# A change to a kernel

A Trainium2 kernel in raw Bass. Each change is traced through the code before it is run; then its result is given, and at the end why.

## The inputs

From the reference program:

~~~python
kernel_name = 'mk_seq_postln_d2_jaxref_r4_781a82'
~~~

The reference program's inputs, by name, type and shape:

~~~text
L0_attn_x: float32 [8, 512, 256]
L0_attn_in_proj_w: float32 [1024, 256]
L0_attn_conv_w: float32 [512, 1, 4]
L0_attn_conv_b: float32 [512]
L0_attn_x_proj_w: float32 [257, 512]
L0_attn_dt_proj_w: float32 [512, 1]
L0_attn_dt_proj_b: float32 [512]
L0_attn_A_log: float32 [1, 128]
L0_attn_norm_w: float32 [512]
L0_attn_out_proj_w: float32 [256, 512]
L0_ffn_w1_w: float32 [1024, 256]
L0_ffn_w1_s: float32 [1024]
L0_ffn_w2_w: float32 [1024, 256]
L0_ffn_w2_s: float32 [1024]
L0_ffn_h1_w: float32 [1024, 1024]
L0_ffn_h1_s: float32 [1024]
L0_ffn_h2_w: float32 [1024, 1024]
L0_ffn_h2_s: float32 [1024]
L0_ffn_w3_w: float32 [256, 1024]
L0_ffn_w3_s: float32 [256]
L1_attn_w_qkv: float32 [768, 256]
L1_attn_w_swiglu: float32 [512, 256]
L1_attn_w_out: float32 [256, 256]
L1_ffn_gate_w: float32 [256, 8]
L1_ffn_fc_w: float32 [8, 256, 1024]
L1_ffn_proj_w: float32 [8, 1024, 256]
~~~

## The kernel

This version passes the check below. Parts that the changes do not touch are left out, as marked.

~~~python
from contextlib import ExitStack
import concourse.bass as bass
from concourse import mybir
import numpy as np
F32 = mybir.dt.float32
BF16 = mybir.dt.bfloat16
U32 = mybir.dt.uint32
ALU = mybir.AluOpType
ACT = mybir.ActivationFunctionType
P = 128
BATCH, SEQ, DIM = 8, 512, 256
INNER = 512
STATE = 128
TAPS = 4
HID = 1024
EXPERTS = 8
TT = SEQ // P
KD = DIM // P
KI = INNER // P
KH = HID // P
PARTS = 3
BLK = 32
BANK = 512
LN_EPS = 1e-5
RMS_EPS = 1.1920929e-07
FIRST = 1
def hold(eng, passed):
    eng.sem_inc(passed, 1)
def project_phase(nc, bank, d):
    with ExitStack() as ctx:
        def sb(name, shape, dt=F32):
            return ctx.enter_context(nc.sbuf_tensor(name, shape, dt))
        counts = []
        def sem(name):
            counts.append(ctx.enter_context(nc.semaphore(name)))
            return counts[-1]
        def dma_sem(name):
            return ctx.enter_context(nc.semaphore(name))
# ... lines 39 to 88 left out
        def _(sp):
            for q in counts:
                sp.sem_inc(q, FIRST)
            for dst, src in ((wx, "wxT"), (wbc, "wbcT"), (cw, "conv_w"), (cb, "conv_b"),
                             (dtw, "dt_w"), (dtb, "dt_b"), (ident, "ident")):
                sp.dma_start(dst[:], d[src]).then_inc(w_in, 16)
            with sp.Fori(0, BATCH // 2) as pair:
                for h in range(2):
                    s = pair * 2 + h
                    for c in range(2):
                        sp.wait_ge(bc_cp, FIRST + s * 2 + c + 1)
                        sp.dma_start(d["BC"][s * 2 + c], bc[:, c]).then_inc(bc_out, 16)
                    for i in range(TT):
                        n = s * TT + i
                        sp.wait_ge(hi_ok, FIRST + n * 2 + 2)
                        sp.wait_ge(mid_ok, FIRST + n * 2 + 2)
                        sp.wait_ge(lo_ok, FIRST + n * 2 + 2)
                        for v in range(2):
                            for c in range(PARTS):
                                sp.dma_start(d["STEP"][v, c, n],
                                             part[:, i % 2, v, c]).then_inc(part_out, 16)
                        if i == 0:
                            sp.wait_ge(bc_out, 16 * 2 * (s + 1))
                            sp.sem_inc(bc_free, 1)
                        sp.wait_ge(part_out, 16 * 2 * PARTS * (n + 1))
                        sp.sem_inc(part_free, 1)
        @block.gpsimd
        def _(pool):
            with pool.Fori(0, BATCH // 2) as pair:
                for h in range(2):
                    s = pair * 2 + h
                    pool.wait_ge(xi_ps, FIRST + s * KI)
                    pool.dma_start(xT[:, h], d["xT"][s]).then_inc(x_in, 16)
        @block.tensor
        def _(pe):
            pe.wait_ge(w_in, 16 * 7)
            with pe.Fori(0, BATCH // 2) as pair:
                for h in range(2):
                    s = pair * 2 + h
                    pe.wait_ge(x_in, 16 * (s + 1))
                    pe.wait_ge(val_ok, FIRST + s * 2 * TT)
                    for e in range(KI):
                        for k in range(KD):
                            mm = pe.matmul(bank[:, e], wx[:, k, e * P:(e + 1) * P], xT[:, h, k],
                                           start=(k == 0), stop=(k == KD - 1))
                        mm.then_inc(xi_ps, 1)
                    pe.wait_ge(xc_ok, FIRST + (s + 1) * KI)
                    pe.wait_ge(bc_cp, FIRST + s * 2)
                    for c in range(2):
                        for k in range(KI):
                            mm = pe.matmul(bank[:, 4 + c], wbc[:, k, 1 + c * STATE:1 + (c + 1) * STATE],
                                           xc[:, k], start=(k == 0), stop=(k == KI - 1))
                        mm.then_inc(bc_ps, 1)
                    pe.wait_ge(r_cp, FIRST + s)
                    for i in range(TT):
                        for k in range(KI):
                            mm = pe.matmul(bank[:, 6, i:i + 1], xc[:, k, i * P:(i + 1) * P], wbc[:, k, 0:1],
                                           start=(k == 0), stop=(k == KI - 1))
                    mm.then_inc(r_ps, 1)
                    pe.wait_ge(xi_cp, FIRST + (s + 1) * KI)
                    for i in range(TT):
                        for k in range(KI):
                            mm = pe.transpose(bank[:, i, k * P:(k + 1) * P], xc[:, k, i * P:(i + 1) * P],
                                              ident[:])
                        mm.then_inc(u_ps, 1)
        @block.scalar
        def _(act):
            with act.Fori(0, BATCH // 2) as pair:
                for h in range(2):
                    s = pair * 2 + h
                    act.wait_ge(pad0, FIRST + 1)
                    act.wait_ge(tap, FIRST + s * KI * TAPS)
                    for e in range(KI):
                        act.wait_ge(xi_ps, FIRST + s * KI + e + 1)
                        act.activation(xpad[:, e, TAPS - 1:], bank[:, e], ACT.Copy).then_inc(xi_cp, 1)
                    act.wait_ge(u_ps, FIRST + s * TT)
                    for e in range(KI):
                        act.wait_ge(tap, FIRST + (s * KI + e + 1) * TAPS)
                        act.activation(xc[:, e], conv[:, e], ACT.Silu).then_inc(xc_ok, 1)
                    act.wait_ge(bc_free, FIRST + s)
                    for c in range(2):
                        act.wait_ge(bc_ps, FIRST + s * 2 + c + 1)
                        act.activation(bc[:, c], bank[:, 4 + c], ACT.Copy).then_inc(bc_cp, 1)
                    for i in range(TT):
                        n, j = s * TT + i, i % 2
                        act.wait_ge(pre_ok, FIRST + n + 1)
                        act.activation(mag[:, j], pre[:, j], ACT.Abs).then_inc(abs_ok, 1)
                        act.wait_ge(abs_ok, FIRST + n + 1)
                        act.activation(mag[:, j], mag[:, j], ACT.Exp, scale=-1.0).then_inc(exp_ok, 1)
                        act.wait_ge(one_ok, FIRST + n + 1)
                        act.activation(lnw[:, j], one[:, j], ACT.Ln).then_inc(ln_ok, 1)
                        act.wait_ge(part_free, FIRST + n)
                        for v in range(2):
                            act.wait_ge(val_ok, FIRST + n * 2 + v + 1)
                            act.activation(part[:, j, v, 0], val[:, j, v], ACT.Copy).then_inc(hi_ok, 1)
                        for v in range(2):
                            act.wait_ge(rest_ok, FIRST + n * 2 + v + 1)
                            act.activation(part[:, j, v, 1], rest[:, j, v], ACT.Copy).then_inc(mid_ok, 1)
        @block.vector
        def _(dve):
            dve.memset(xpad[:, :, 0:TAPS - 1], 0.0).then_inc(pad0, 1)
            dve.wait_ge(w_in, 16 * 7)
            dve.wait_ge(pad0, FIRST + 1)
            with dve.Fori(0, BATCH // 2) as pair:
                for h in range(2):
                    s = pair * 2 + h
                    dve.wait_ge(xc_ok, FIRST + s * KI)
                    for e in range(KI):
                        dve.wait_ge(xi_cp, FIRST + s * KI + e + 1)
                        for t in range(TAPS):
                            at = (s * KI + e) * TAPS + t
                            if t == 0:
                                dve.tensor_scalar(conv[:, e], xpad[:, e, 0:SEQ], cw[:, e, 0:1], cb[:, e:e + 1],
                                                  ALU.mult, ALU.add).then_inc(tap, 1)
                            else:
                                dve.wait_ge(tap, FIRST + at)
                                dve.scalar_tensor_tensor(out=conv[:, e], in0=xpad[:, e, t:t + SEQ],
                                                         scalar=cw[:, e, t:t + 1], in1=conv[:, e],
                                                         op0=ALU.mult, op1=ALU.add).then_inc(tap, 1)
                    dve.wait_ge(r_ps, FIRST + s + 1)
                    dve.tensor_copy(r[:, :], bank[:, 6, 0:TT]).then_inc(r_cp, 1)
                    dve.wait_ge(r_cp, FIRST + s + 1)
                    for i in range(TT):
                        n, j = s * TT + i, i % 2
                        dve.scalar_tensor_tensor(out=pre[:, j], in0=dtw[:], scalar=r[:, i:i + 1], in1=dtb[:],
                                                 op0=ALU.mult, op1=ALU.add).then_inc(pre_ok, 1)
                        dve.wait_ge(exp_ok, FIRST + n + 1)
                        dve.tensor_scalar(one[:, j], mag[:, j], 1.0, None, ALU.add).then_inc(one_ok, 1)
                        dve.wait_ge(one_ok, FIRST + n + 1)
                        dve.wait_ge(ln_ok, FIRST + n + 1)
                        dve.scalar_tensor_tensor(out=mag[:, j], in0=one[:, j], scalar=-1.0, in1=mag[:, j],
                                                 op0=ALU.add, op1=ALU.subtract).then_inc(err_ok, 1)
                        dve.wait_ge(err_ok, FIRST + n + 1)
                        dve.tensor_tensor(lnw[:, j], lnw[:, j], mag[:, j], ALU.subtract).then_inc(log_ok, 1)
                        dve.wait_ge(log_ok, FIRST + n + 1)
                        dve.wait_ge(hi_ok, FIRST + n * 2)
                        dve.scalar_tensor_tensor(out=val[:, j, 0], in0=pre[:, j], scalar=0.0, in1=lnw[:, j],
                                                 op0=ALU.max, op1=ALU.add).then_inc(val_ok, 1)
                        dve.wait_ge(val_ok, FIRST + n * 2 + 1)
                        dve.wait_ge(u_ps, FIRST + n + 1)
                        dve.tensor_tensor(val[:, j, 1], val[:, j, 0], bank[:, i], ALU.mult).then_inc(val_ok, 1)
                        for v in range(2):
                            dve.wait_ge(hi_ok, FIRST + n * 2 + v + 1)
                            dve.wait_ge(val_ok, FIRST + n * 2 + v + 1)
                            dve.tensor_tensor(rest[:, j, v], val[:, j, v], part[:, j, v, 0],
                                              ALU.subtract).then_inc(rest_ok, 1)
                        for v in range(2):
                            dve.wait_ge(mid_ok, FIRST + n * 2 + v + 1)
                            dve.wait_ge(rest_ok, FIRST + n * 2 + v + 1)
                            dve.tensor_tensor(part[:, j, v, 2], rest[:, j, v], part[:, j, v, 1],
                                              ALU.subtract).then_inc(lo_ok, 1)
LANES = 4
TEAMS = BATCH // LANES
GROUP = 4
CHUNKS = BLK // GROUP
UNITS = LANES * BLK
READS = LANES * CHUNKS
HALVES = 2
TURNS = SEQ // (HALVES * BLK)
POOL_COLS = 352
DT_BANKS, V_BANKS, Y_BANKS = 2, 4, LANES // 2
A_SLOTS = 6
H_SLOTS = 2 * LANES * GROUP
CREDIT = HALVES * UNITS
def scan_phase(nc, bank, d):
    with ExitStack() as ctx:
        def sb(name, shape, dt=F32):
            return ctx.enter_context(nc.sbuf_tensor(name, shape, dt))
        def sem(name):
            return ctx.enter_context(nc.semaphore(name))
        pick = sb("s_pick", [P, BLK, P], BF16)
        a_log = sb("s_a_log", [P, 1])
        a_neg = sb("s_a_neg", [P, 2])
        step = sb("s_step", [P, HALVES, LANES, 2, INNER], BF16)
        bcol = sb("s_bcol", [P, HALVES, LANES, BLK])
        ccol = sb("s_ccol", [P, HALVES, LANES, BLK])
        cdiag = sb("s_cdiag", [P, HALVES, LANES, GROUP, CHUNKS, 32])
        decay = sb("s_decay", [P, A_SLOTS, INNER])
        kept = sb("s_kept", [P, LANES, INNER])
        h = sb("s_h", [P, H_SLOTS, INNER])
        y = sb("s_y", [P, Y_BANKS, INNER])
        w_in = sem("s_w_in")
        zeroed = sem("s_zeroed")
        a_ok = sem("s_a_ok")
        in_blk = [sem(f"s_in_blk{k}") for k in range(HALVES)]
        diag_ok = sem("s_diag_ok")
        dt_ps = sem("s_dt_ps")
        v_ps = sem("s_v_ps")
        decay_ok = sem("s_decay_ok")
        pool_kept = sem("s_pool_kept")
        dve_kept = sem("s_dve_kept")
        h_ok = sem("s_h_ok")
        h_zero = sem("s_h_zero")
        read_ok = sem("s_read_ok")
        y_cp = sem("s_y_cp")
        y_out = sem("s_y_out")
        passed = sem("s_passed")
        sp_passed = sem("s_sp_passed")
        block = ctx.enter_context(nc.Block())
        DT0, V0, Y0 = 0, DT_BANKS, DT_BANKS + V_BANKS
        IN_ONE = LANES * (2 * PARTS + 2) * 16
        def turns(team, it):
            return team * TURNS + it
        @block.sync
        def _(sp):
            sp.dma_start(pick[:], d["pick"]).then_inc(w_in, 16)
            sp.dma_start(a_log[:], d["A_log"]).then_inc(w_in, 16)
            with sp.Fori(0, TEAMS) as team:
                with sp.Fori(0, TURNS) as it:
                    n = turns(team, it)
                    for k in range(HALVES):
                        sp.wait_ge(h_ok, n * (HALVES * UNITS) + CREDIT + (k + 1 - HALVES) * UNITS)
                        hold(sp, sp_passed)
                        sp.wait_ge(diag_ok, n * (HALVES * LANES) + CREDIT + (k + 1 - HALVES) * LANES)
                        hold(sp, sp_passed)
                        for b in range(LANES):
                            s = team * LANES + b
                            for v in range(2):
                                for c in range(PARTS):
                                    sp.dma_start(step[c * BLK:(c + 1) * BLK, k, b, v],
                                                 d["STEP_BLK"][v, c, s * (SEQ // BLK) + it * HALVES + k]
                                                 ).then_inc(in_blk[k], 16)
                            for c, dst in ((0, bcol), (1, ccol)):
                                sp.dma_start(dst[:, k, b],
                                             d["BC"][s * 2 + c, :, bass.ds((it * HALVES + k) * BLK, BLK)]
                                             ).then_inc(in_blk[k], 16)
        @block.tensor
        def _(pe):
            pe.sem_inc(read_ok, CREDIT)
            pe.wait_ge(w_in, 32)
            pe.wait_ge(zeroed, 2)
            with pe.Fori(0, TEAMS) as team:
                with pe.Fori(0, TURNS) as it:
                    n = turns(team, it)
                    u0 = n * (HALVES * UNITS)
                    def read_out(g, b):
                        k, c = g // CHUNKS, g % CHUNKS
                        pe.wait_ge(h_ok, u0 + CREDIT + (g + 1) * GROUP * LANES - LANES + b + 1)
                        if c == 0:
                            pe.wait_ge(diag_ok, (n * HALVES + k) * LANES + CREDIT + b + 1)
                        if c == 0 and b % 2 == 0:
                            pe.wait_ge(y_cp, (n * HALVES + k) * Y_BANKS + CREDIT + b // 2 + 1 - Y_BANKS)
                        for q in range(GROUP):
                            slot = ((g * GROUP + q) * LANES + b) % H_SLOTS
                            mm = pe.matmul(bank[q * 32:(q + 1) * 32, Y0 + b // 2], cdiag[:, k, b, q, c],
                                           h[:, slot], start=(c == 0 and b % 2 == 0),
                                           stop=(c == CHUNKS - 1 and b % 2 == 1))
                        mm.then_inc(read_ok, 1)
                    for k in range(HALVES):
                        pe.wait_ge(in_blk[k], (n + 1) * IN_ONE)
                        for t in range(BLK):
                            for b in range(LANES):
                                u = k * UNITS + LANES * t + b
                                pe.wait_ge(decay_ok, u0 + CREDIT + u + 1 - DT_BANKS)
                                pe.matmul(bank[:, DT0 + u % DT_BANKS], pick[:, t], step[:, k, b, 0],
                                          start=True, stop=True).then_inc(dt_ps, 1)
                                pe.wait_ge(h_ok, u0 + CREDIT + u + 1 - V_BANKS)
                                pe.matmul(bank[:, V0 + u % V_BANKS], pick[:, t], step[:, k, b, 1],
                                          start=True, stop=True).then_inc(v_ps, 1)
                            g = k * CHUNKS + t // GROUP
                            if g:
                                read_out(g - 1, t % GROUP)
                    for b in range(LANES):
                        read_out(HALVES * CHUNKS - 1, b)
        @block.scalar
        def _(act):
            act.sem_inc(decay_ok, CREDIT)
            act.sem_inc(y_cp, CREDIT)
            act.dma_start(a_neg[:, 0:1], d["A_log"]).then_inc(y_out, 16)
            act.wait_ge(y_out, 16)
            act.wait_ge(w_in, 32)
            act.activation(a_neg[:, 0:1], a_log[:], ACT.Exp).then_inc(a_ok, 1)
            act.wait_ge(a_ok, 1)
            act.activation(a_neg[:, 1:2], a_neg[:, 0:1], ACT.Copy, scale=-1.0).then_inc(a_ok, 1)
            act.wait_ge(a_ok, 2)
            with act.Fori(0, TEAMS) as team:
                with act.Fori(0, TURNS) as it:
                    n = turns(team, it)
                    u0 = n * (HALVES * UNITS)
                    def y_copy(k, j):
                        act.wait_ge(read_ok, (n * HALVES + k + 1) * READS + CREDIT - (LANES - 2 * j - 2))
                        at = (n * HALVES + k) * Y_BANKS + j
                        act.wait_ge(y_out, 16 + 16 * GROUP * 2 * at)
                        act.activation(y[:, j], bank[:, Y0 + j], ACT.Copy).then_inc(y_cp, 1)
                        act.wait_ge(y_cp, at + CREDIT + 1)
                        for b in range(2 * j, 2 * j + 2):
                            s = team * LANES + b
                            for q in range(GROUP):
                                row = q * 32 + b % 2 * CHUNKS
                                act.dma_start(d["Y_BLK"][s * (SEQ // BLK) + it * HALVES + k, q],
                                              y[row:row + CHUNKS, j]).then_inc(y_out, 16)
                    for u in range(HALVES * UNITS):
                        act.wait_ge(dt_ps, u0 + u + 1)
                        act.wait_ge(pool_kept, u0 + CREDIT + u + 1 - A_SLOTS)
                        act.wait_ge(dve_kept, u0 + CREDIT + u + 1 - A_SLOTS)
                        act.activation(decay[:, u % A_SLOTS], bank[:, DT0 + u % DT_BANKS], ACT.Exp,
                                       scale=a_neg[:, 1:2]).then_inc(decay_ok, 1)
                        k, late = u // UNITS, u % UNITS
                        if k and late in (12, 19):
                            y_copy(k - 1, late // 19)
                    for j in range(Y_BANKS):
                        y_copy(HALVES - 1, j)
            act.wait_ge(y_out, 16 + 16 * GROUP * BATCH * (SEQ // BLK))
        def kept_waits(eng, team, u0, u):
            eng.wait_ge(decay_ok, u0 + CREDIT + u + 1)
            eng.wait_ge(h_ok, u0 + CREDIT + u + 1 - LANES)
            if u < LANES:
                eng.wait_ge(h_zero, (team + 1) * LANES)
        @block.gpsimd
        def _(pool):
            pool.memset(step[PARTS * BLK:], 0.0).then_inc(zeroed, 1)
            pool.sem_inc(pool_kept, CREDIT)
            pool.sem_inc(diag_ok, CREDIT)
            with pool.Fori(0, TEAMS) as team:
                with pool.Fori(0, TURNS) as it:
                    n = turns(team, it)
                    u0 = n * (HALVES * UNITS)
                    def diagonals(k):
                        pool.wait_ge(in_blk[k], (n + 1) * IN_ONE)
                        pool.wait_ge(zeroed, 2)
                        pool.wait_ge(read_ok, (n * HALVES + k + 1 - HALVES) * READS + CREDIT)
                        for b in range(LANES):
                            flat = cdiag[:, k, b].rearrange("p q c m -> p q (c m)")
                            first = b % 2 * CHUNKS
                            hold(pool, passed)
                            pool.tensor_copy(flat[:, :, first:first + 33 * (CHUNKS - 1) + 1:33],
                                             ccol[:, k, b].rearrange("p (c q) -> p q c", q=GROUP)
                                             ).then_inc(diag_ok, 1)
                    for u in range(HALVES * UNITS):
                        if u % UNITS == LANES:
                            diagonals(u // UNITS)
                        kept_waits(pool, team, u0, u)
                        pool.tensor_tensor(kept[:, u % LANES, 0:POOL_COLS], decay[:, u % A_SLOTS, 0:POOL_COLS],
                                           h[:, (u - LANES) % H_SLOTS, 0:POOL_COLS], ALU.mult).then_inc(pool_kept, 1)
        @block.vector
        def _(dve):
            dve.memset(cdiag[:], 0.0).then_inc(zeroed, 1)
            dve.sem_inc(dve_kept, CREDIT)
            dve.sem_inc(h_ok, CREDIT)
            with dve.Fori(0, TEAMS) as team:
                dve.wait_ge(read_ok, team * (TURNS * HALVES * READS) + CREDIT)
                for b in range(LANES):
                    dve.memset(h[:, H_SLOTS - LANES + b], 0.0).then_inc(h_zero, 1)
                with dve.Fori(0, TURNS) as it:
                    n = turns(team, it)
                    u0 = n * (HALVES * UNITS)
                    def keep(u):
                        kept_waits(dve, team, u0, u)
                        dve.tensor_tensor(kept[:, u % LANES, POOL_COLS:], decay[:, u % A_SLOTS, POOL_COLS:],
                                          h[:, (u - LANES) % H_SLOTS, POOL_COLS:], ALU.mult).then_inc(dve_kept, 1)
                    keep(0)
                    for u in range(HALVES * UNITS):
                        k, t, b = u // UNITS, u % UNITS // LANES, u % LANES
                        if u + 1 < HALVES * UNITS:
                            keep(u + 1)
                        dve.wait_ge(pool_kept, u0 + CREDIT + u + 1)
                        dve.wait_ge(dve_kept, u0 + CREDIT + u + 1)
                        dve.wait_ge(v_ps, u0 + u + 1)
                        if u % (GROUP * LANES) == b:
                            dve.wait_ge(read_ok, n * (HALVES * READS) + CREDIT
                                        + (u // (GROUP * LANES) - 2) * LANES + b + 1)
                        if u % UNITS == 0:
                            dve.wait_ge(in_blk[k], (n + 1) * IN_ONE)
                        dve.scalar_tensor_tensor(out=h[:, u % H_SLOTS], in0=bank[:, V0 + u % V_BANKS],
                                                 scalar=bcol[:, k, b, t:t + 1], in1=kept[:, b],
                                                 op0=ALU.mult, op1=ALU.add).then_inc(h_ok, 1)
def mix_phase(nc, bank, d, out):
    with ExitStack() as ctx:
        def sb(name, shape, dt=F32):
            return ctx.enter_context(nc.sbuf_tensor(name, shape, dt))
        def sem(name):
            return ctx.enter_context(nc.semaphore(name))
        names = {"wz": [P, KD, INNER], "wo": [P, KI, DIM], "w1": [P, KD, HID], "w2": [P, KD, HID],
                 "h1": [P, KH, HID], "h2": [P, KH, HID], "w3": [P, KH, DIM], "qkv": [P, KD, 3 * DIM],
                 "swi": [P, KD, 2 * DIM], "wout": [P, KD, DIM], "gate": [P, KD, EXPERTS],
                 "s1": [P, KH], "s2": [P, KH], "sh1": [P, KH], "sh2": [P, KH], "s3": [P, DIM],
                 "norm_w": [P, INNER], "ident": [P, P], "lane": [P, EXPERTS]}
        w = {k: sb("m_" + k, shape) for k, shape in names.items()}
        fc = sb("m_fc", [P, 2, KD, HID])
        pj = sb("m_pj", [P, 2, KH, DIM])
        xT = sb("m_xT", [P, KD, SEQ])
        x = sb("m_x", [P, TT, DIM])
        xn = sb("m_xn", [P, TT, DIM])
        cT = sb("m_cT", [P, KD, SEQ])
        ha = sb("m_ha", [P, KH, SEQ])
        hb = sb("m_hb", [P, KH, SEQ])
        st = sb("m_st", [P, TT, 6])
        mv = sb("m_mv", [P, TT, 2])
# ... lines 477 to 487 left out
        def S(name):
            if name not in sems:
                sems[name] = sem("m_" + name)
            return sems[name]
        DMA_SEMS = "w_in y_in x_in xT_in fc_in pj_in out_dma".split()
        all_sems = """w_in const_ok y_in x_in xT_in z_ps z_ok sq rs_ln rs_ok g1 g_ok gT_ps gT_ok o_ps
            pre st_ok mv_ok ln_l ln_ok lnx xt_ps xt_a xt_v gate_ps up_ps silu_ok hid_ok h1_ps h1_ok h2_ps h2_ok
            w3_ps w3_s xsq xrs_l xrs_ok xr_c xr_ok xnT_ps xnT_a xnT_v qk_ps v_ps qk_sq qk_l qk_rs qk_n qkT_ps eq_ok ew_ok kv_ok
            one_ok cw_ok ckv_ok d1_ok den_ok rec_ok yc_ok uv_ps sg_ok hh_ok at_ps lg_ps top_l nmx_ok ex_ok top_e ix_ok ixf_ok
            sel0_ok sel_ok gsum grec gw_ok fc_in pj_in fc_ps fc_ok pj_ps acc out_ok out_dma passed sp_passed""".split()
        for n in all_sems:
            S(n)
        yt, sz, gT = ha[:, 0:KI], ha[:, KI:], hb[:, 0:KI]
        NW = len(names)
        @block.sync
        def _(sp):
            for name, q in sems.items():
                if name not in DMA_SEMS:
                    sp.sem_inc(q, FIRST)
            for k in names:
                sp.dma_start(w[k][:], d[k]).then_inc(S("w_in"), 16)
            with sp.Fori(0, BATCH) as s:
                sp.wait_ge(S("fc_ok"), FIRST + s * EXPERTS * KH)
                hold(sp, S("sp_passed"))
                sp.wait_ge(S("pj_ps"), FIRST + s * EXPERTS * TT)
                hold(sp, S("sp_passed"))
                sp.dma_start(yt, d["Y_TILES"][s]).then_inc(S("y_in"), 16)
                sp.wait_ge(S("out_ok"), FIRST + s)
                hold(sp, S("sp_passed"))
                sp.dma_start(x[:], d["x_tiles"][s]).then_inc(S("x_in"), 16)
                for e in range(EXPERTS):
                    sp.wait_ge(S("fc_ps"), FIRST + (s * EXPERTS + e) * KH + 2 * KH - 2 * KH)
                    hold(sp, S("sp_passed"))
                    sp.dma_start(fc[:, e % 2], d["fc"][e]).then_inc(S("fc_in"), 16)
                    sp.wait_ge(S("pj_ps"), FIRST + (s * EXPERTS + e) * TT)
                    hold(sp, S("sp_passed"))
                    sp.dma_start(pj[:, e % 2], d["pj"][e]).then_inc(S("pj_in"), 16)
                sp.wait_ge(S("lnx"), FIRST + (s + 1) * 4 * TT)
                hold(sp, S("sp_passed"))
                sp.dma_start(out[s], xn[:]).then_inc(S("out_dma"), 16)
                sp.wait_ge(S("out_dma"), 16 * (s + 1))
                sp.sem_inc(S("out_ok"), 1)
        @block.gpsimd
        def _(pool):
            pool.memset(eps_ln, LN_EPS).then_inc(S("const_ok"), 1)
            pool.memset(eps_rms, RMS_EPS).then_inc(S("const_ok"), 1)
            with pool.Fori(0, BATCH) as s:
                pool.wait_ge(S("z_ps"), FIRST + s * TT)
                pool.dma_start(xT[:], d["xT"][s]).then_inc(S("xT_in"), 16)
        @block.tensor
        def _(pe):
            pe.wait_ge(S("w_in"), 16 * NW)
            def product(dst, lhs, rhs, n):
                for k in range(n):
                    mm = pe.matmul(dst, lhs(k), rhs(k), start=(k == 0), stop=(k == n - 1))
                return mm
            def turn(s, which, src_sem, src_n, first_bank, free):
                for i in range(TT):
                    pe.wait_ge(src_sem, FIRST + src_n + i + 1)
                    if i == 0:
                        for f, n in free:
                            pe.wait_ge(f, FIRST + n)
                    for k in range(KD):
                        mm = pe.transpose(bank[:, first_bank + k, i * P:(i + 1) * P],
                                          xn[:, i, k * P:(k + 1) * P], w["ident"][:])
                mm.then_inc(S(which), 1)
            with pe.Fori(0, BATCH) as s:
                pe.wait_ge(S("xT_in"), 16 * (s + 1))
                pe.wait_ge(S("lnx"), FIRST + s * 4 * TT)
# ... lines 557 to 559 left out
                for i in range(TT):
                    pe.wait_ge(S("g_ok"), FIRST + s * TT + i + 1)
                    for k in range(KI):
                        mm = pe.transpose(bank[:, 4 + i, k * P:(k + 1) * P], yt[:, i, k * P:(k + 1) * P],
                                          w["ident"][:])
                    mm.then_inc(S("gT_ps"), 1)
                for i in range(TT):
                    pe.wait_ge(S("gT_ok"), FIRST + s * TT + i + 1)
# ... lines 568 to 612 left out
                for c in range(2 * KD):
                    for i in range(TT):
                        mm = pe.transpose(bank[:, c, i * P:(i + 1) * P], ha[:, i, c * P:(c + 1) * P], w["ident"][:])
                    mm.then_inc(S("qkT_ps"), 1)
                pe.wait_ge(S("yc_ok"), FIRST + (s + 1) * KD)
                for f in range(2 * KD):
# ... lines 619 to 627 left out
                for i in range(TT):
                    mm = product(bank[:, 4, i * EXPERTS:(i + 1) * EXPERTS], lambda k: cT[:, k, i * P:(i + 1) * P],
                                 lambda k: w["gate"][:, k], KD)
                mm.then_inc(S("lg_ps"), 1)
                def up(e):
                    pe.wait_ge(S("fc_in"), 16 * (s * EXPERTS + e + 1))
                    for j in range(KH):
                        n = (s * EXPERTS + e) * KH + j
                        if e or j >= 4:
                            pe.wait_ge(S("fc_ok"), FIRST + n - 3)
                        product(bank[:, j % 4], lambda k: fc[:, e % 2, k, j * P:(j + 1) * P], lambda k: cT[:, k], KD
                                ).then_inc(S("fc_ps"), 1)
                def down(e):
                    hid = (ha, hb)[e % 2]
                    pe.wait_ge(S("pj_in"), 16 * (s * EXPERTS + e + 1))
                    pe.wait_ge(S("fc_ok"), FIRST + (s * EXPERTS + e + 1) * KH)
                    for i in range(TT):
                        if e:
                            pe.wait_ge(S("acc"), FIRST + (s * (EXPERTS - 1) + e - 1) * TT + i + 1)
                        elif i == 0:
                            pe.wait_ge(S("gw_ok"), FIRST + (s + 1) * TT)
                        product(bank[:, 4 + i, 0:DIM], lambda k: hid[:, k, i * P:(i + 1) * P],
                                lambda k: pj[:, e % 2, k], KH).then_inc(S("pj_ps"), 1)
                up(0)
                for e in range(EXPERTS):
                    if e + 1 < EXPERTS:
                        up(e + 1)
                    down(e)
        @block.scalar
        def _(act):
            act.wait_ge(S("w_in"), 16 * NW)
            act.wait_ge(S("const_ok"), FIRST + 2)
            def inverse_root(dst, src, scale, eps, ln_sem, ok_sem, n):
                act.activation(dst, src, ACT.Ln, bias=eps, scale=scale).then_inc(ln_sem, 1)
                act.wait_ge(ln_sem, FIRST + n + 1)
                act.activation(dst, dst, ACT.Exp, scale=-0.5).then_inc(ok_sem, 1)
            def norm(s, m):
                act.wait_ge(S("mv_ok"), FIRST + (s * 4 + m + 1) * TT)
                inverse_root(sm[:, 0:TT], mv[:, :, 1], 1.0, eps_ln, S("ln_l"), S("ln_ok"), s * 4 + m)
            with act.Fori(0, BATCH) as s:
                act.wait_ge(S("y_in"), 16 * (s + 1))
                act.wait_ge(S("pj_ps"), FIRST + s * EXPERTS * TT)
                for i in range(TT):
                    act.activation(hb[:, KI + i], yt[:, i], ACT.Square, accum_out=sm[:, 8 + i:9 + i]
                                   ).then_inc(S("sq"), 1)
                act.wait_ge(S("sq"), FIRST + (s + 1) * TT)
                inverse_root(sm[:, 12:16], sm[:, 8:12], 1.0 / INNER, eps_rms, S("rs_ln"), S("rs_ok"), s)
                for i in range(TT):
                    act.wait_ge(S("z_ps"), FIRST + s * TT + i + 1)
                    act.activation(sz[:, i], bank[:, i], ACT.Silu).then_inc(S("z_ok"), 1)
                for i in range(TT):
                    act.wait_ge(S("gT_ps"), FIRST + s * TT + i + 1)
                    act.activation(gT[:, :, i * P:(i + 1) * P],
                                   bank[:, 4 + i].rearrange("p (k t) -> p k t", k=KI), ACT.Copy
                                   ).then_inc(S("gT_ok"), 1)
                norm(s, 0)
                act.wait_ge(S("xt_ps"), FIRST + 2 * s + 1)
                act.activation(cT[:, 0], bank[:, 4], ACT.Copy).then_inc(S("xt_a"), 1)
                for j in range(KH):
                    act.wait_ge(S("gate_ps"), FIRST + s * KH + j + 1)
# ... lines 688 to 706 left out
                act.wait_ge(S("xnT_ps"), FIRST + s + 1)
                act.activation(cT[:, 0], bank[:, 0], ACT.Copy).then_inc(S("xnT_a"), 1)
                for i in range(TT):
                    act.wait_ge(S("qk_ps"), FIRST + s * TT + i + 1)
# ... lines 711 to 724 left out
                act.wait_ge(S("xt_ps"), FIRST + 2 * s + 2)
                act.activation(cT[:, 0], bank[:, 0], ACT.Copy).then_inc(S("xt_a"), 1)
                act.wait_ge(S("nmx_ok"), FIRST + s + 1)
                for i in range(TT):
                    act.activation(ex[:, i], bank[:, 4, i * EXPERTS:(i + 1) * EXPERTS], ACT.Exp,
                                   bias=sm[:, 40 + i:41 + i]).then_inc(S("ex_ok"), 1)
                for e in range(EXPERTS):
                    hid = (ha, hb)[e % 2]
                    for j in range(KH):
                        act.wait_ge(S("fc_ps"), FIRST + (s * EXPERTS + e) * KH + j + 1)
                        if j == 0 and e >= 2:
                            act.wait_ge(S("pj_ps"), FIRST + (s * EXPERTS + e - 1) * TT)
                        elif j == 0:
# ... lines 738 to 741 left out
        def _(dve):
# ... lines 743 to 757 left out
            with dve.Fori(0, BATCH) as s:
# ... lines 759 to 763 left out
                for i in range(TT):
                    dve.wait_ge(S("g1"), FIRST + s * TT + i + 1)
                    dve.tensor_tensor(yt[:, i], yt[:, i], w["norm_w"][:], ALU.mult).then_inc(S("g_ok"), 1)
                dve.wait_ge(S("x_in"), 16 * (s + 1))
                for i in range(TT):
# ... lines 769 to 866 left out
                    for i in range(TT):
                        n = (s * EXPERTS + e) * TT + i
                        dve.wait_ge(S("pj_ps"), FIRST + n + 1)
                        if e:
                            dve.wait_ge(S("acc"), FIRST + (s * (EXPERTS - 1) + e - 1) * TT + i + 1)
                        dve.scalar_tensor_tensor(out=x[:, i], in0=bank[:, 4 + i, 0:DIM],
                                                 scalar=gw[:, i, e:e + 1], in1=x[:, i] if e else xn[:, i],
                                                 op0=ALU.mult, op1=ALU.add
                                                 ).then_inc(S("acc" if e < EXPERTS - 1 else "pre"), 1)
                norm(s, 3, x)
def block_kernel(nc, d, out):
    with ExitStack() as ctx:
        bank = ctx.enter_context(nc.psum_tensor("bank", [P, 8, BANK], F32))
        step = nc.dram_tensor("step_parts", (2 * PARTS * BATCH * SEQ, INNER), BF16, kind="Internal").ap()
        bcm = nc.dram_tensor("b_and_c", (BATCH * 2 * STATE, SEQ), F32, kind="Internal").ap()
        y = nc.dram_tensor("y_scan", (BATCH * SEQ, INNER), F32, kind="Internal").ap()
        d = dict(d)
        d["STEP"] = step.rearrange("(v c n p) d -> v c n p d", v=2, c=PARTS, p=P)
        d["STEP_BLK"] = step.rearrange("(v c n p) d -> v c n p d", v=2, c=PARTS, p=BLK)
        d["BC"] = bcm.rearrange("(n p) t -> n p t", p=P)
        d["Y_BLK"] = y.rearrange("(n c q) d -> n q c d", c=BLK // GROUP, q=GROUP)
        d["Y_TILES"] = y.rearrange("(s i p) d -> s p i d", i=TT, p=P)
        project_phase(nc, bank, d)
        scan_phase(nc, bank, d)
        mix_phase(nc, bank, d, out)
def kernel(**inputs):
    import concourse.bacc as _bacc
    from concourse.bass_utils import run_bass_kernel_spmd as _run
    g = {k: np.asarray(v) for k, v in inputs.items()}
    def tall(a):
        return a.reshape(a.shape[0] // P, P, -1).transpose(1, 0, 2)
    def row(a):
        return np.broadcast_to(a.reshape(1, -1), (P, a.size))
    def col(a):
        return a.reshape(-1, P).T
    x = g["L0_attn_x"]
    w_in = g["L0_attn_in_proj_w"]
    xp = g["L0_attn_x_proj_w"]
    pick = np.zeros((P, BLK, P), np.float32)
    for c in range(PARTS):
        for t in range(BLK):
            pick[c * BLK + t, t] = 1.0
    arrays = {
        "xT": x.transpose(0, 2, 1).reshape(BATCH, KD, P, SEQ).transpose(0, 2, 1, 3),
        "x_tiles": x.reshape(BATCH, TT, P, DIM).transpose(0, 2, 1, 3),
        "wxT": tall(w_in[:INNER].T), "wz": tall(w_in[INNER:].T), "wbcT": tall(xp.T),
        "conv_w": tall(g["L0_attn_conv_w"][:, 0]), "conv_b": col(g["L0_attn_conv_b"]),
        "dt_w": row(g["L0_attn_dt_proj_w"]), "dt_b": row(g["L0_attn_dt_proj_b"]),
        "A_log": g["L0_attn_A_log"].T, "norm_w": row(g["L0_attn_norm_w"]),
        "wo": tall(g["L0_attn_out_proj_w"].T),
        "w1": tall(g["L0_ffn_w1_w"].T), "w2": tall(g["L0_ffn_w2_w"].T),
        "h1": tall(g["L0_ffn_h1_w"].T), "h2": tall(g["L0_ffn_h2_w"].T), "w3": tall(g["L0_ffn_w3_w"].T),
        "s1": col(g["L0_ffn_w1_s"]), "s2": col(g["L0_ffn_w2_s"]), "sh1": col(g["L0_ffn_h1_s"]),
        "sh2": col(g["L0_ffn_h2_s"]), "s3": row(g["L0_ffn_w3_s"]),
        "qkv": tall(g["L1_attn_w_qkv"].T), "swi": tall(g["L1_attn_w_swiglu"].T),
        "wout": tall(g["L1_attn_w_out"].T), "gate": tall(g["L1_ffn_gate_w"]),
        "fc": np.stack([tall(a) for a in g["L1_ffn_fc_w"]]), "pj": np.stack([tall(a) for a in g["L1_ffn_proj_w"]]),
        "ident": np.eye(P, dtype=np.float32),
        "lane": row(np.arange(EXPERTS, dtype=np.float32)),
        "pick": pick.astype(mybir.dt.np(BF16)),
    }
    nc = _bacc.Bacc("TRN2", target_bir_lowering=False, num_devices=1)
    d, feed = {}, {}
    for k, a in arrays.items():
        a = np.ascontiguousarray(a)
        feed[f"in_{k}"] = a
        d[k] = nc.dram_tensor(f"in_{k}", a.shape, mybir.dt.from_np(a.dtype), kind="ExternalInput").ap()
    out = nc.dram_tensor("out", (BATCH, P, TT, DIM), F32, kind="ExternalOutput").ap()
    block_kernel(nc, d, out)
    r = _run(nc, [feed], core_ids=[0]).results[0]["out"]
    return np.ascontiguousarray(np.asarray(r).transpose(0, 2, 1, 3)).reshape(BATCH, SEQ, DIM)
~~~

## The check

Each version is built for the chip and then run in the instruction-level simulator with its race detector on. The run must end, and the outputs must be finite and agree with the reference within bounds. A version can fail by a data race, a semaphore race, a deadlock, NaN or inf, wrong values, a read of memory that it has not written, or a refusal by the build. The simulator fills memory that was never written with NaN and refuses most reads of bytes that still belong to an earlier tile.

## Change 1, to the kernel above

~~~diff
--- before.py
+++ after.py
@@ -250,6 +250,9 @@
 A_SLOTS = 6
 H_SLOTS = 2 * LANES * GROUP
 CREDIT = HALVES * UNITS
+STORES = Y_BANKS * GROUP
+COPY_AT = (12, 19)
+STORE_AT = tuple(range(24, 24 + 12 * STORES, 12))
 def scan_phase(nc, bank, d):
     with ExitStack() as ctx:
         def sb(name, shape, dt=F32):
@@ -314,26 +317,30 @@
                                              ).then_inc(in_blk[k], 16)
         @block.tensor
         def _(pe):
-            pe.sem_inc(read_ok, CREDIT)
+            pe.sem_inc(read_ok, CREDIT - LANES)
             pe.wait_ge(w_in, 32)
-            pe.wait_ge(zeroed, 2)
+            pe.wait_ge(zeroed, 3)
+            for j in range(Y_BANKS):
+                for q in range(GROUP):
+                    pe.matmul(bank[q * 32:(q + 1) * 32, Y0 + j], cdiag[:, 0, 0, q, 0], h[:, 0],
+                              start=True, stop=False)
+            def read_out(n, g, b):
+                k, c = g // CHUNKS % HALVES, g % CHUNKS
+                pe.wait_ge(h_ok, n * (HALVES * UNITS) + CREDIT + (g + 1) * GROUP * LANES - LANES + b + 1)
+                if c == 0:
+                    pe.wait_ge(diag_ok, (n * HALVES + k) * LANES + CREDIT + b + 1)
+                if c == 0 and b % 2 == 0:
+                    pe.wait_ge(y_cp, (n * HALVES + k) * Y_BANKS + CREDIT + b // 2 + 1)
+                for q in range(GROUP):
+                    slot = ((g * GROUP + q) * LANES + b) % H_SLOTS
+                    mm = pe.matmul(bank[q * 32:(q + 1) * 32, Y0 + b // 2], cdiag[:, k, b, q, c],
+                                   h[:, slot], start=(c == 0 and b % 2 == 0),
+                                   stop=(c == CHUNKS - 1 and b % 2 == 1))
+                mm.then_inc(read_ok, 1)
             with pe.Fori(0, TEAMS) as team:
                 with pe.Fori(0, TURNS) as it:
                     n = turns(team, it)
                     u0 = n * (HALVES * UNITS)
-                    def read_out(g, b):
-                        k, c = g // CHUNKS, g % CHUNKS
-                        pe.wait_ge(h_ok, u0 + CREDIT + (g + 1) * GROUP * LANES - LANES + b + 1)
-                        if c == 0:
-                            pe.wait_ge(diag_ok, (n * HALVES + k) * LANES + CREDIT + b + 1)
-                        if c == 0 and b % 2 == 0:
-                            pe.wait_ge(y_cp, (n * HALVES + k) * Y_BANKS + CREDIT + b // 2 + 1 - Y_BANKS)
-                        for q in range(GROUP):
-                            slot = ((g * GROUP + q) * LANES + b) % H_SLOTS
-                            mm = pe.matmul(bank[q * 32:(q + 1) * 32, Y0 + b // 2], cdiag[:, k, b, q, c],
-                                           h[:, slot], start=(c == 0 and b % 2 == 0),
-                                           stop=(c == CHUNKS - 1 and b % 2 == 1))
-                        mm.then_inc(read_ok, 1)
                     for k in range(HALVES):
                         pe.wait_ge(in_blk[k], (n + 1) * IN_ONE)
                         for t in range(BLK):
@@ -347,9 +354,12 @@
                                           start=True, stop=True).then_inc(v_ps, 1)
                             g = k * CHUNKS + t // GROUP
                             if g:
-                                read_out(g - 1, t % GROUP)
-                    for b in range(LANES):
-                        read_out(HALVES * CHUNKS - 1, b)
+                                read_out(n, g - 1, t % GROUP)
+                            elif t == 0:
+                                for b in range(LANES):
+                                    read_out(n, -1, b)
+            for b in range(LANES):
+                read_out(TEAMS * TURNS, -1, b)
         @block.scalar
         def _(act):
             act.sem_inc(decay_ok, CREDIT)
@@ -361,22 +371,18 @@
             act.wait_ge(a_ok, 1)
             act.activation(a_neg[:, 1:2], a_neg[:, 0:1], ACT.Copy, scale=-1.0).then_inc(a_ok, 1)
             act.wait_ge(a_ok, 2)
+            def y_copy(m, j):
+                act.wait_ge(read_ok, m * READS + CREDIT - (LANES - 2 * j - 2))
+                act.wait_ge(y_out, m * (STORES * 16) + 16)
+                act.activation(y[:, j], bank[:, Y0 + j], ACT.Copy).then_inc(y_cp, 1)
+            def y_store(m, i):
+                j, q = i // GROUP, i % GROUP
+                act.wait_ge(y_cp, m * Y_BANKS + CREDIT + j + 1)
+                act.dma_start(d["Y_BLK"][m, j, q], y[q * 32:q * 32 + 2 * CHUNKS, j]).then_inc(y_out, 16)
             with act.Fori(0, TEAMS) as team:
                 with act.Fori(0, TURNS) as it:
                     n = turns(team, it)
                     u0 = n * (HALVES * UNITS)
-                    def y_copy(k, j):
-                        act.wait_ge(read_ok, (n * HALVES + k + 1) * READS + CREDIT - (LANES - 2 * j - 2))
-                        at = (n * HALVES + k) * Y_BANKS + j
-                        act.wait_ge(y_out, 16 + 16 * GROUP * 2 * at)
-                        act.activation(y[:, j], bank[:, Y0 + j], ACT.Copy).then_inc(y_cp, 1)
-                        act.wait_ge(y_cp, at + CREDIT + 1)
-                        for b in range(2 * j, 2 * j + 2):
-                            s = team * LANES + b
-                            for q in range(GROUP):
-                                row = q * 32 + b % 2 * CHUNKS
-                                act.dma_start(d["Y_BLK"][s * (SEQ // BLK) + it * HALVES + k, q],
-                                              y[row:row + CHUNKS, j]).then_inc(y_out, 16)
                     for u in range(HALVES * UNITS):
                         act.wait_ge(dt_ps, u0 + u + 1)
                         act.wait_ge(pool_kept, u0 + CREDIT + u + 1 - A_SLOTS)
@@ -384,11 +390,16 @@
                         act.activation(decay[:, u % A_SLOTS], bank[:, DT0 + u % DT_BANKS], ACT.Exp,
                                        scale=a_neg[:, 1:2]).then_inc(decay_ok, 1)
                         k, late = u // UNITS, u % UNITS
-                        if k and late in (12, 19):
-                            y_copy(k - 1, late // 19)
-                    for j in range(Y_BANKS):
-                        y_copy(HALVES - 1, j)
-            act.wait_ge(y_out, 16 + 16 * GROUP * BATCH * (SEQ // BLK))
+                        if late in COPY_AT:
+                            y_copy(n * HALVES + k, COPY_AT.index(late))
+                        if late in STORE_AT:
+                            y_store(n * HALVES + k, STORE_AT.index(late))
+            last = TEAMS * TURNS * HALVES
+            for j in range(Y_BANKS):
+                y_copy(last, j)
+            for i in range(STORES):
+                y_store(last, i)
+            act.wait_ge(y_out, 16 + (last + 1) * STORES * 16)
         def kept_waits(eng, team, u0, u):
             eng.wait_ge(decay_ok, u0 + CREDIT + u + 1)
             eng.wait_ge(h_ok, u0 + CREDIT + u + 1 - LANES)
@@ -405,7 +416,7 @@
                     u0 = n * (HALVES * UNITS)
                     def diagonals(k):
                         pool.wait_ge(in_blk[k], (n + 1) * IN_ONE)
-                        pool.wait_ge(zeroed, 2)
+                        pool.wait_ge(zeroed, 3)
                         pool.wait_ge(read_ok, (n * HALVES + k + 1 - HALVES) * READS + CREDIT)
                         for b in range(LANES):
                             flat = cdiag[:, k, b].rearrange("p q c m -> p q (c m)")
@@ -423,6 +434,7 @@
         @block.vector
         def _(dve):
             dve.memset(cdiag[:], 0.0).then_inc(zeroed, 1)
+            dve.memset(h[:], 0.0).then_inc(zeroed, 1)
             dve.sem_inc(dve_kept, CREDIT)
             dve.sem_inc(h_ok, CREDIT)
             with dve.Fori(0, TEAMS) as team:
@@ -506,12 +518,14 @@
                     sp.sem_inc(q, FIRST)
             for k in names:
                 sp.dma_start(w[k][:], d[k]).then_inc(S("w_in"), 16)
-            with sp.Fori(0, BATCH) as s:
+            with sp.Fori(0, TEAMS) as team, sp.Fori(0, LANES) as b:
+                s = team * LANES + b
                 sp.wait_ge(S("fc_ok"), FIRST + s * EXPERTS * KH)
                 hold(sp, S("sp_passed"))
                 sp.wait_ge(S("pj_ps"), FIRST + s * EXPERTS * TT)
                 hold(sp, S("sp_passed"))
-                sp.dma_start(yt, d["Y_TILES"][s]).then_inc(S("y_in"), 16)
+                for k in range(P // BLK):
+                    sp.dma_start(yt[k * BLK:(k + 1) * BLK], d["Y_SEQ"][team, b, k]).then_inc(S("y_in"), 16)
                 sp.wait_ge(S("out_ok"), FIRST + s)
                 hold(sp, S("sp_passed"))
                 sp.dma_start(x[:], d["x_tiles"][s]).then_inc(S("x_in"), 16)
@@ -665,7 +679,7 @@
                 act.wait_ge(S("mv_ok"), FIRST + (s * 4 + m + 1) * TT)
                 inverse_root(sm[:, 0:TT], mv[:, :, 1], 1.0, eps_ln, S("ln_l"), S("ln_ok"), s * 4 + m)
             with act.Fori(0, BATCH) as s:
-                act.wait_ge(S("y_in"), 16 * (s + 1))
+                act.wait_ge(S("y_in"), 16 * (P // BLK) * (s + 1))
                 act.wait_ge(S("pj_ps"), FIRST + s * EXPERTS * TT)
                 for i in range(TT):
                     act.activation(hb[:, KI + i], yt[:, i], ACT.Square, accum_out=sm[:, 8 + i:9 + i]
@@ -879,13 +893,14 @@
         bank = ctx.enter_context(nc.psum_tensor("bank", [P, 8, BANK], F32))
         step = nc.dram_tensor("step_parts", (2 * PARTS * BATCH * SEQ, INNER), BF16, kind="Internal").ap()
         bcm = nc.dram_tensor("b_and_c", (BATCH * 2 * STATE, SEQ), F32, kind="Internal").ap()
-        y = nc.dram_tensor("y_scan", (BATCH * SEQ, INNER), F32, kind="Internal").ap()
+        y = nc.dram_tensor("y_scan", (LANES * BLK + BATCH * SEQ, INNER), F32, kind="Internal").ap()
         d = dict(d)
         d["STEP"] = step.rearrange("(v c n p) d -> v c n p d", v=2, c=PARTS, p=P)
         d["STEP_BLK"] = step.rearrange("(v c n p) d -> v c n p d", v=2, c=PARTS, p=BLK)
         d["BC"] = bcm.rearrange("(n p) t -> n p t", p=P)
-        d["Y_BLK"] = y.rearrange("(n c q) d -> n q c d", c=BLK // GROUP, q=GROUP)
-        d["Y_TILES"] = y.rearrange("(s i p) d -> s p i d", i=TT, p=P)
+        d["Y_BLK"] = y.rearrange("(m j r q) d -> m j q r d", j=Y_BANKS, r=2 * CHUNKS, q=GROUP)
+        d["Y_SEQ"] = y[LANES * BLK:].rearrange("(g i k b r) d -> g b k r i d", g=TEAMS, k=P // BLK,
+                                               b=LANES, r=BLK)
         project_phase(nc, bank, d)
         scan_phase(nc, bank, d)
         mix_phase(nc, bank, d, out)
~~~

### Trace

1. The hunks, in order.
 - Constants: STORES = 2*4 = 8, COPY_AT = (12, 19), STORE_AT = 24, 36, ..., 108 (eight values).
 - Tensor: `read_ok` seeded with 252, not 256; `zeroed` waited to 3; eight opening matmuls into banks 6 and 7; `read_out` takes `n`, accepts g = -1, and waits for a `y_cp` value 2 higher. Four reads at t == 0 replace the four at the end of each turn, and four follow the loops.
 - Scalar: `y_copy(m, j)` and `y_store(m, i)` split; eight 16-row stores per half; the last block is handled after the loops; the final `y_out` changes.
 - GpSimd: `zeroed` 3. Vector: `memset(h[:])` raises `zeroed`.
 - Mix: SP loop split into team and b; `yt` loaded by four DMAs from `Y_SEQ`; `y_in` scaled by 4.
 - DRAM: `y_scan` gains 128 rows; `Y_BLK` and `Y_SEQ` views.

2. Who raises `zeroed`? Pool `memset(step[PARTS * BLK:])`, DVE `memset(cdiag[:])`, DVE `memset(h[:])`: three. PE passes only after all three, so the opening matmuls read written zeros in `cdiag[:, 0, 0, q, 0]` and `h[:, 0]`. Operands are 128x32 by 128x512 fp32 with output at partitions 0/32/64/96, one bank each. The four q cover all 128 partitions of banks 6 and 7.

3. First dummy group: g = -1 gives k = -1 % 2 = 1, c = 7. The `h_ok` wait is 256 + 0 - 4 + b + 1 = 253..256, met by the 256 credit. Slots are ((-4+q)*4+b) % 32 = 16..31, zeroed; `cdiag[:, 1, b, q, 7]` is zeroed too. start is False, but the opening matmul with start=True cleared and set the bits in each bank and quadrant. The Trainium skill's PSUM page says a matmul without the first flag accumulates where the bit is set. This gives 0 + 0. Stop comes at b = 1 and b = 3.

4. Does DVE memset slots 28..31 under those reads? It waits `read_ok` >= 256 for team 0; 252 plus four reads is 256. PE reaches them after t = 0's units 0..3. These need `decay_ok` 258 at u = 3, supplied by ACT u = 1, whose `pool_kept` and `dve_kept` waits are 252, below credit. V waits reach 256, also credit. So PE needs no state written by DVE there; no cycle. That same wait also puts the full `memset(h[:])` before the small ones, because PE could not read before `zeroed` 3.

5. Can pool rewrite `cdiag[:, 0, 0]` while an opening matmul reads it? Its `read_ok` wait for m = 0 is only 224, met by the bare seed. But `diagonals(0)` follows keeps u = 0..3, whose waits include `h_zero` >= 4, hence `read_ok` 256, which comes after the opening matmuls; the tensor page gives PE matmuls completing in program order. Closed. For m = 1 the wait is 256, all dummy reads of `cdiag[:, 1]` finished.

6. `read_ok` arithmetic. After read (n, g, b) the value is 256 + 64n + 4g + b + 1, the former numbering. Each turn makes 4 + 15*4 = 64 increments. DVE group 1 of turn 1 waits 256 + 64 - 4 + b + 1 = 317 + b, which is (0, 15, b), now done at t = 0 of turn 1. DVE group 0 waits 313 + b, group 14, done in turn 0. Slots 16..31 are therefore not overwritten before the deferred reads. Pool m = 3 waits 256 + 64 = 320, the end of half 1, also reached at turn 1's t = 0.

7. Team boundary, n = 8. After team 0, `read_ok` = 252 + 512 = 764. DVE wants 768 before clearing slots 28..31. PE first runs units 0..3 of n = 8: V at u = 3 wants `h_ok` 8*256 + 256, all of team 0, which DVE has already produced. ACT decays u = 0, 1 want earlier kept values only. SP refills wait on team-0 `h_ok` and `diag_ok`. PE then makes the four reads, giving 768. No cycle.

8. `y_cp`. Copy (m, j) reads block m-1 and leaves 256 + 2m + j + 1. PE at c = 0, b = 2j waits exactly that. First trip: PE issues units 16..19, then read (0, 0, 0) wants 257. ACT copies after decay u = 12, when `read_ok` is >= 254; dummy reads b = 0, 1 give that at t = 0. Read b = 2 comes after unit 27 and wants 258; ACT copies at u = 19. Decay 19 needs keeps through 13, whose h inputs need no later read. Middle trip m = 1: copy 0 at u = 140 wants 286, the group 7 reads b = 0, 1, done after unit 135; copy 1 at 147 wants 288, done after unit 143. Neither closes a loop. Banks never meet: ACT reads bank 6+j only after its odd lane's final read, and PE re-enters only after the copy.

9. `y_out`. The opening DMA gives 16; each m issues 8*16 = 128. Copy m waits 16 + 128m, the full total issued by then, so partial completions of later stores cannot fill it. Stores at late 24..108 all come after copies at 12 and 19, and y[:, 0] is waited out before the next copy. Each store waits `y_cp` for its j: the ACT-written data is complete.

10. Last trips. PE's `read_out(16, -1, b)` waits `h_ok` up to 16*256 + 256 = 4352, the final value. `read_ok` ends at 252 + 1024 + 4 = 1280; copies (32, 0) and (32, 1) wait 1278 and 1280. The final `y_out` is 16 + 33*128 = 4240, equal to the increments. Stores index m = 0..32.

11. Layout. The diagonal sets column c + 8*(b%2), so bank row = 32q + r with r = 8(b%2) + c. `Y_BLK` flat row = 128m + 64j + 4r + q = 128m + 32b + 4c + q. Time in the block is 4c + q: correct. Rows: 128 + 4096 = 4224 = 33*128, in bounds. Source and destination are both [16, 512].

12. `Y_SEQ`, past 128 rows: 2048g + 512i + 128k + 32b + r. Block m-1 = 16*team + 4i + k matches n*2 + half. Token = 128i + 32k + r, so partition 32k + r, tile i, sequence 4*team + b. The i extent is 4096/1024 = 4. Each DMA is [32, 4, 512] into `yt[k*32:...]`, partitions in dim 0 only. Real rows come from m = 1..32; dummy row 0..127 is never read.

13. `y_in`: four DMAs of 16 per s, and ACT waits 64(s+1), the full count. WAR waits on `fc_ok` and `pj_ps` still precede all four. `s = team * LANES + b` has the same form as `turns`. Lines 759 to 763, which may read `yt` on DVE, are left out; the printed names (`rs_ok` after the `y_in` wait on ACT) do not show a stale count, and nothing is guessed. ScalarE's norm code is unchanged in what is printed.

14. Weighing. No fault was met in the traced lines. The riskiest new access is the deferred read of slots 28..31 at a team boundary against DVE's clearing memset; `dve.wait_ge(read_ok, team * (TURNS * HALVES * READS) + CREDIT)`, with the seed lowered by LANES, closes it. Next is pool's first diagonal against the opening matmuls, closed by `h_zero` in `kept_waits`. The forecast is a pass, with some doubt left for the unseen mix lines.

Verdict before the run: it passes the check (chance of passing: 88 in 100).

### Result

The version failed with a data race.

~~~text
RaceCondition: Single-core race (core 0)
WRITE(s_decay) without proper synchronization with prior op READ(s_decay) which is Pool instruction #275, but this WRITE is only synchronized with Pool instructions through #274.
Prior Instruction I-7427 :  PL TensorTensor wait:S[s_h_ok]>=R[Pool_tmp_7403] out=[dt.float32@s_kept_set:[[2048, 128], [1, 352]]] in=[dt.float32@s_decay_set:[[3072, 128], [1, 352]], dt.float32@s_h_set+12288:[[16384, 128], [1, 352]]] op=AluOpType.mult  update:S[s_pool_kept]++1
Current Instruction I-3888 : ACT Activation wait:S[s_dve_kept]>=R[Activation_tmp_3884] out=[dt.float32@s_decay_set:[[3072, 128], [1, 512]]] in=[dt.float32@bank_set:[[4096, 128], [1, 512]], 0, dt.float32@s_a_neg_set+1:[[2, 128], [1, 1]], 0] func=ActivationFunctionType.Exp  update:S[s_decay_ok]++1
~~~

## Trying a fix

The message's ACT write of decay slot 0 is ordered only through Pool #274. Pool #275 reads that slot with `h` slot 24 (12288/512) and kept slot 0, which fits u = 252. ACT's u = 0 of the next turn reuses slot 0, because `u % A_SLOTS` restarts each turn and 256 % 6 = 4. Its `u0 + CREDIT + u + 1 - A_SLOTS` covers keeps only through 250. Units 1 to 3 likewise meet 253 to 255. Formerly the turn-end `y_copy(HALVES - 1, j)` calls waited for reads depending on every keep; moving them behind the loops removed that cover. Step 7 missed this. A repair needs a ring length dividing 256. Eight slots mend ACT, Pool and DVE through one constant and keep the deferred copies. The other rings (2, 4, 32) divide 256.

~~~diff
--- before.py
+++ after.py
@@ -248,5 +248,5 @@
 POOL_COLS = 352
 DT_BANKS, V_BANKS, Y_BANKS = 2, 4, LANES // 2
-A_SLOTS = 6
+A_SLOTS = 8
 H_SLOTS = 2 * LANES * GROUP
 CREDIT = HALVES * UNITS
~~~

With eight slots, u = 0 of a turn overwrites the slot of the previous turn's u = 248, exactly the last keep its two waits count. The first trip waits for 249, below the credit. `decay` grows from 12 to 16 KiB per partition; the scan's tensors total about 150 KiB, within the usable space. ACT's kept waits only become weaker, so no new wait cycle arises. The remaining risk is a fault hidden later in the scan or in the mix loads. Chance of passing: 88 in 100.

The patched version passed the check.

The pass confirms that with eight slots the waits order ACT's writes behind both readers, though the patched version was not run on a chip. It cures the fault and keeps every part of the change; the cost is 4 KiB more `decay` per partition. One phrase of the try is loose to the point of being false: "moving them behind the loops". Only the last block's copies follow the loops; the others run in the next half at `COPY_AT`. The sentence "A repair needs a ring length dividing 256" is too strict: with six slots, a wait at units 0 to 3 for all keeps of the turn before, `u0 + CREDIT` on both kept counts, would also order these writes (not run).

## Why change 1 failed

By itself, a wait of one ring length covers the last reader of every slot across a turn only if the length divides 256; this follows from the code's arithmetic. Before the change, PE's end-of-turn `read_out` calls also waited on `h_ok` for units 252 to 255 before the next `dt_ps`. The change puts those reads behind units 0 to 3 of the next turn. The highest `h_ok` wait left before that `dt_ps`, for unit 255's V matmul, reaches only unit 251, so Pool's keep of unit 252 (#275) stays unordered. The Trainium skill says engines are unsynchronized without semaphores, so on a chip ACT could overwrite `decay` before Pool reads it (not run).

The trace in hindsight. No step checked the `decay` ring for overwriting. Steps 4, 7 and 8 counted ACT's waits on it only to rule out a cycle. Step 7 came nearest: "ACT decays u = 0, 1 want earlier kept values only". That rules out a cycle, but the step did not ask whether `- A_SLOTS` reaches the last reader of the slot.

Step 1 noted that the four end-of-turn reads moved, and steps 3 and 10 counted their `h_ok` waits in the first and last trips, but no step asked what those waits, or the turn-end copies, had covered for `decay`. Comparing 256 with each ring size would have shown the one that does not divide it.

Step 14 therefore met no fault in the traced lines and ranked another access as riskiest. The recounted `read_ok`, `y_cp` and `y_out` values in steps 6, 8, 9 and 10 hold.

To carry over. When a change removes a drain at the end of a loop turn, check every ring indexed by a counter that restarts there: if the ring size does not divide the turn's unit count, a wait of one ring length does not by itself cover the last reader of every slot.
